# A change to a kernel

A Trainium2 kernel in raw Bass. Each change is traced through the code before it is run; then its result is given, and at the end why.

## The inputs

From the reference program:

~~~python
kernel_name = 'mk_metaformer_d1_conv_nchw256_r4_a75307'
~~~

The reference program's inputs, by name, type and shape:

~~~text
x: float32 [32, 64, 56, 56]
L0_conv_weight: float32 [64, 64, 3, 3]
L0_conv_gamma: float32 [64]
L0_conv_beta: float32 [64]
L0_ffn_Wr: float32 [64, 8]
L0_ffn_br: float32 [8]
L0_ffn_W1: float32 [8, 64, 64]
L0_ffn_b1: float32 [8, 64]
L0_ffn_g1: float32 [8, 64]
L0_ffn_be1: float32 [8, 64]
L0_ffn_m1: float32 [8, 64]
L0_ffn_v1: float32 [8, 64]
L0_ffn_W2: float32 [8, 64, 64]
L0_ffn_b2: float32 [8, 64]
L0_ffn_g2: float32 [8, 64]
L0_ffn_be2: float32 [8, 64]
L0_ffn_m2: float32 [8, 64]
L0_ffn_v2: float32 [8, 64]
L0_ffn_Wo: float32 [8, 64, 64]
L0_ffn_bo: float32 [8, 64]
~~~

## The kernel

This version passes the check below. Parts that the changes do not touch are left out, as marked.

~~~python
from contextlib import ExitStack
import concourse.bass as bass
from concourse import mybir
F32 = mybir.dt.float32
F32R = mybir.dt.float32r
F16 = mybir.dt.float16
BF16 = mybir.dt.bfloat16
I32 = mybir.dt.int32
ALU = mybir.AluOpType
ACT = mybir.ActivationFunctionType
AX = mybir.AxisListType
P = 128
B, C, H, W = 32, 64, 56, 56
E = 8
PAIRS = E // 2
RP = H // 2
KERNEL = 3
TAPS = KERNEL * KERNEL
GA = 4
KG = RP // GA
NA = KG * W
TWOS = B // 2
XRING = 2
SRING = 2
TILES = ((0, 0), (1, 1), (0, 1), (1, 0))
STEPS = 2
G = 4
BG = B // G
NG = BG * W
QUADS = E // 4
UNITS = G * QUADS
POINTS = 6
LN_EPS, BN1_EPS, BNF_EPS = 1e-5, 1e-5, 1e-3
EXP_MASK = 0x7F800000
SQRT2 = 2.0 ** 0.5
class Schedule:
    def __init__(self, t, x1, centre, power, var, root, square, inv, logits, gate, turn, wb):
        self.t, self.x1, self.centre, self.power = t, x1, centre, power
        self.var, self.root, self.square, self.inv = var, root, square, inv
        self.logits, self.gate, self.turn, self.wb = logits, gate, turn, wb
def metaformer_kernel(nc, x, cw, gamma, beta, Wr, br, W1, b1, g1, be1, m1, v1, W2, b2, g2, be2, m2, v2, Wo, bo, out):
    with ExitStack() as ctx:
        def sb(name, shape, dt, to=ctx):
            return to.enter_context(nc.sbuf_tensor(name, shape, dt))
        def sem(name):
            return ctx.enter_context(nc.semaphore(name))
# ... lines 47 to 51 left out
        to_half = sb("to_half", [C, 2, C], F32)
# ... lines 53 to 62 left out
        wr = sb("wr", [P, E], F32)
# ... lines 64 to 68 left out
        wT = sb("wT", [C, W], F32)
        bn = sb("bn", [P, 31], F32)
        SCALE, OFFSET, SW, OFFSET1 = bn[:, 0:1], bn[:, 1:2], bn[:, 2:3], bn[:, 16:17]
        OLD_MEAN, OLD, NEW, MEANS, MEAN, MINUS_MEAN = bn[:, 17:18], bn[:, 18:20], bn[:, 20:22], bn[:, 22:23], bn[:, 12:13], bn[:, 30:31]
# ... lines 73 to 94 left out
        t = sb("t", [P, G, NG], F32)
        xc = sb("xc", [P, 2, STEPS, 2, NG], F32)
        spread = sb("spread", [P, STEPS, 2, NG], F32)
        rs = sb("rs", [P, NG], F32)
        sq = sb("sq", [P, NG], F32)
        vareps = sb("vareps", [P, NG], F32)
        upper = sb("upper", [P, NG], F32)
        xin = sb("xin", [P, 2, B, W], F32)
        placed = sb("placed", [C, PAIRS * 2, W], F32)
        feat2 = sb("feat2", [P, 2, NG], F32)
        feat = sb("feat", [P, 2, W], F32)
        gate = sb("gate", [W, 2, E], F32)
        gate_e = sb("gate_e", [W, 2, E], F32)
        gate_s = sb("gate_s", [W, 2, 2], F32)
        wb = sb("wb", [P, 2, PAIRS, 2, W], F32)
        gconst = sb("gconst", [P, 2, W], F32)
        rs_rows = nc.dram_tensor("rs_rows", [2, 2, STEPS, 2, NG], F32).ap()
        ps = ctx.enter_context(nc.psum_tensor("ps", [P, 8, 512], F32))
        L1_BANKS, L2_BANKS, ACC_BANKS, FIRST_BANKS = 0, (2, 4), 6, (4, 0)
        s_cw = sem("s_cw")
        s_ffn = sem("s_ffn")
        s_w2 = sem("s_w2")
        s_const = sem("s_const")
        s_zero = sem("s_zero")
        s_dve = sem("s_dve")
        f_pool = sem("f_pool")
        f_act = sem("f_act")
        f_dve = sem("f_dve")
        s_act = sem("s_act")
        s_pe = sem("s_pe")
# ... lines 125 to 133 left out
        s_bn = sem("s_bn")
        x_loaded = [sem(f"x_loaded{p}") for p in range(STEPS)]
        t_done = sem("t_done")
        x1_done = sem("x1_done")
        centre_done = sem("centre_done")
        xc_kept = sem("xc_kept")
        xc_done = sem("xc_done")
        var_done = sem("var_done")
        var_read = sem("var_read")
        root_steps = sem("root_steps")
        root_done = sem("root_done")
        rs_done = sem("rs_done")
        d_rs = sem("d_rs")
        rs_kept = sem("rs_kept")
        first_spread = sem("first_spread")
        rb_loaded = [sem(f"rb_loaded{p}") for p in range(STEPS)]
        u_done = [sem(f"u_done{p}") for p in range(STEPS)]
        feat_done = sem("feat_done")
        logits_done = sem("logits_done")
        gate_sub = sem("gate_sub")
        gate_exp = sem("gate_exp")
        gate_done = sem("gate_done")
        logits_read = sem("logits_read")
        wT_full = sem("wT_full")
        wT_done = sem("wT_done")
        placed_done = sem("placed_done")
        wb_full = sem("wb_full")
        wb_done = sem("wb_done")
        g_full = sem("g_full")
        g_done = sem("g_done")
# ... lines 164 to 168 left out
        z2_full = [sem(f"z2_full{i}") for i in range(2)]
        v_done = [sem(f"v_done{i}") for i in range(2)]
        centre_free = sem("centre_free")
        logits_free = sem("logits_free")
# ... lines 173 to 182 left out
        RING2 = 2
        A_BANKS, CONV_BANKS = (0, 2), (4, 6)
        N_CW, N_W2, N_FFN = 4, 3, 29
        def xa_slot(m):
            return m % XRING
        N_XA = 64
        LATE = 2
        NEW_SHARE = LATE / TWOS
        FOLD_VAR = 3
        FOLD_ALL = 34
        HALVES = POINTS * UNITS
        STEADY = Schedule(
            t=(12, 15, 18, 21), x1=(20, 24, 26, 32), centre=(31, 43), power=(33, 45),
            var=52, root=54, square=57, inv=(60, 62), logits=87, gate=90, turn=93, wb=95)
        AHEAD = Schedule(
            t=(0, 0, 0, 0), x1=(0, 0, 0, 0), centre=(), power=(),
            var=3, root=3, square=3, inv=(3, 3), logits=5, gate=6, turn=7, wb=8)
        def places_at(when, h):
            return [g for g in range(len(when)) if when[g] == h]
        def body_of_chunks(chunk):
            for k in range(RP):
                chunk(k, k % 2, k == 0, min(RP - 1 - k, 2))
        def prep_point(prep, k, s, left, half):
            if left:
                prep(STEADY, k + 1, 1 - s, half + HALVES)
            if left > 1:
                prep(STEADY, k + 2, s, half)
        with nc.Block() as block:
            @block.sync
            def _(sp):
                for s in stored:
                    sp.sem_inc(s, 16)
                for h in range(2):
                    sp.dma_start(cwt[64 * h:64 * h + 64], cw).then_inc(s_cw, 16)
                    sp.dma_start(gb[64 * h:64 * h + 64, 0:1], gamma.rearrange("(c o) -> c o", o=1)).then_inc(s_cw, 16)
                def load_images(m):
                    if m >= XRING:
                        sp.wait_ge(a_centred, GA * (m - XRING) + GA)
                    for n in range(2):
                        for h in range(2):
                            xb = x[2 * m + (n ^ h), :, RP * h:RP * h + RP, :].rearrange("c k w -> c (k w)")
                            sp.dma_start(xa[64 * h:64 * h + 64, xa_slot(m), n].rearrange("p g e -> p (g e)"), xb).then_inc(s_xa[xa_slot(m)], 16)
                for m in range(TWOS):
                    load_images(m)
                def load_half(q, s, p):
                    images = slice(2 * BG * p, 2 * BG * p + 2 * BG)
                    for h in range(2):
                        sp.dma_start(xin[64 * h:64 * h + 64, s, images], x[images, :, RP * h + q, :].rearrange("b c w -> c b w")).then_inc(x_loaded[p], 16)
                sp.wait_ge(a_stats, 1)
                for q in range(2):
                    for p in range(STEPS):
                        if q:
                            sp.wait_ge(x_loaded[p], 32)
                        load_half(q, q, p)
                def spread_rs(q, s):
                    sp.wait_ge(rs_done, q + 1)
                    for i in range(2 * STEPS):
                        sp.dma_start(rs_rows[s, :, i // 2, i % 2], rs[32 * i:32 * i + 2, :]).then_inc(rs_kept, 16)
                    sp.wait_ge(rs_kept, 32 * STEPS * q)
                    for p in range(STEPS):
                        for h in range(2):
                            sp.dma_start(spread[64 * h:64 * h + 64, p],
                                         rs_rows[s, h, p:p + 1].broadcast_to([C, 2, NG])).then_inc(rb_loaded[p], 16)
                def store(k, g):
                    images = slice(BG * g, BG * g + BG)
                    sp.wait_ge(sum_done, G * k + g + 1)
                    for h in range(2):
                        sp.dma_start(out[images, :, RP * h + k, :].rearrange("b c w -> c b w"),
                                     o[64 * h:64 * h + 64, images]).then_inc(stored[g], 16)
                def chunk(k, s, first, left):
                    if left > 1:
                        sp.wait_ge(x1g_done, G * k + 2)
                        load_half(k + 2, s, 0)
                    if not first:
                        store(k - 1, G - 1)
                    if left > 1:
                        sp.wait_ge(x1g_done, G * k + G)
                        load_half(k + 2, s, 1)
                    if left:
                        spread_rs(k + 1, 1 - s)
                    for g in range(G - 1):
                        store(k, g)
                    if not left:
                        store(k, G - 1)
                body_of_chunks(chunk)
                for s in stored:
                    sp.wait_ge(s, 32 * RP + 16)
            @block.gpsimd
            def _(pool):
                for s, n in (*((u, 1) for u in u_done), (feat_done, 1)):
                    pool.sem_inc(s, n)
                nc.gpsimd.memset(ident[:], 0.0).then_inc(s_const, 1)
                nc.gpsimd.memset(halves[:], 0.0).then_inc(s_const, 1)
                nc.gpsimd.memset(ones64[:], 0.0)
# ... lines 277 to 292 left out
                for i, vec in enumerate((g1, v1, g2, v2)):
                    dma(rows[:, i, :], vec.rearrange("(o e) h -> o (e h)", o=1).broadcast_to([P, E * C])).then_inc(s_ffn, 16)
                for i, vec in enumerate((g1, v1, b1, m1, be1)):
                    dma(cols[:, i, 0, :], vec.rearrange("(q two) h -> (two h) q", two=2), allow_slow_non_contiguous=True).then_inc(s_ffn, 16)
                for i, vec in enumerate((g2, v2, b2, m2, be2)):
                    for hi in range(2):
                        dma(cols[64 * hi:64 * hi + 64, i, 1, :], vec.rearrange("(t n) h -> t h n", t=2)[hi], allow_slow_non_contiguous=True).then_inc(s_ffn, 16)
                for hi in range(2):
                    dma(wraw[64 * hi:64 * hi + 64], W1.rearrange("e d h -> d e h")).then_inc(s_ffn, 16)
                    dma(wo[64 * hi:64 * hi + 64], Wo.rearrange("(t n) h c -> t h n c", t=2)[hi]).then_inc(s_ffn, 16)
                dma(gb[0:64, 1:2], beta.rearrange("(c o) -> c o", o=1)).then_inc(s_ffn, 16)
                dma(gb[64:128, 1:2], beta.rearrange("(c o) -> c o", o=1)).then_inc(s_ffn, 16)
                for hi in range(2):
                    dma(brb[:, hi, :], br.rearrange("(o e) -> o e", o=1).broadcast_to([W, E])).then_inc(s_ffn, 16)
                dma(w2raw[:], W2.rearrange("(q two) h k -> (two h) q k", two=2)).then_inc(s_w2, 16)
                pool.wait_ge(s_zero, 2)
                for hi in range(2):
                    dma(wr[64 * hi:64 * hi + 64, :], Wr).then_inc(s_ffn, 16)
                    dma(expert_const[E * hi:E * hi + E, 64 * hi:64 * hi + 64], bo).then_inc(s_w2, 16)
                T = nc.gpsimd
                count = [0]
                def step(ins):
                    count[0] += 1
                    ins.then_inc(f_pool, 1)
                    pool.wait_ge(f_pool, count[0])
                def inverse_root(var, first):
                    step(T.tensor_tensor(var, var, first, ALU.mult))
                    step(T.tensor_tensor(var, var, first, ALU.mult))
                    step(T.tensor_scalar(var, var, -0.5, 1.5, ALU.mult, ALU.add))
                    step(T.tensor_tensor(first, first, var, ALU.mult))
                def row(i):
                    return rows[:, i, :]
                def col(i):
                    return cols[:, i].rearrange("p a q -> p (a q)")
# ... lines 327 to 355 left out
                def norm(q, s, p):
                    pool.wait_ge(rb_loaded[p], 32 * q)
                    nc.gpsimd.tensor_tensor(xc[:, s, p], xc[:, s, p], spread[:, p], ALU.mult).then_inc(u_done[p], 1)
                FEAT_STEPS = 3
                def feature(q, s):
                    for p in range(STEPS):
                        pool.wait_ge(u_done[p], q + 2)
                    pool.wait_ge(logits_done, q + 1)
                    nc.gpsimd.tensor_tensor(feat2[:], xc[:, s, 0], xc[:, s, 1], ALU.add).then_inc(p_feat, 1)
                    for n, half in enumerate((NG // 2, NG // 4)):
                        pool.wait_ge(p_feat, FEAT_STEPS * q - FEAT_STEPS + n + 1)
                        nc.gpsimd.tensor_tensor(feat2[:, :, 0:half], feat2[:, :, 0:half], feat2[:, :, half:2 * half], ALU.add).then_inc(p_feat, 1)
                    pool.wait_ge(p_feat, FEAT_STEPS * q)
                    nc.gpsimd.tensor_tensor(feat[:], feat2[:, :, 0:W], feat2[:, :, W:2 * W], ALU.add).then_inc(feat_done, 1)
                def add_const(k, s, g):
                    if g == 0:
                        pool.wait_ge(g_done, k + 1)
                    pool.wait_ge(stored[g], 32 * k + 16)
                    images = slice(BG * g, BG * g + BG)
                    nc.gpsimd.tensor_tensor(o[:, images, :], xin[:, s, images, :], gconst[:, s:s + 1, :].broadcast_to([P, BG, W]),
                                            ALU.add).then_inc(x1g_done, 1)
                def add_upper(k, g):
                    pool.wait_ge(upper_done, G * k + g + 2)
                    pool.wait_ge(out_done, G * k + g + 2)
                    og = o[:, BG * g:BG * g + BG, :].rearrange("p b w -> p (b w)")
                    nc.gpsimd.tensor_tensor(og, og, upper[:], ALU.add).then_inc(sum_done, 1)
                def chunk(k, s, first, left):
                    for g in range(G - 1):
                        add_const(k, s, g)
                    if not first:
                        add_upper(k - 1, G - 1)
                    add_const(k, s, G - 1)
                    add_upper(k, 0)
                    if left:
                        for p in range(STEPS):
                            norm(k + 1, 1 - s, p)
                        feature(k + 1, 1 - s)
                    add_upper(k, 1)
                    add_upper(k, 2)
                    if not left:
                        add_upper(k, G - 1)
                body_of_chunks(chunk)
            @block.tensor
            def _(pe):
# ... lines 400 to 407 left out
                last.then_inc(s_pe, 1)
                def centre_images(m, turn, slot, g):
                    if g == 0:
                        pe.wait_ge(s_xa[slot], N_XA * turn + N_XA)
                    pe.wait_ge(a_signed, GA * m + g + 1)
                    pe.sem_inc(a_free, 1)
                    for low, high in TILES:
                        rows_ = slice(64 * low, 64 * low + 64)
                        last = mm(ps[64 * high:64 * high + 64, A_BANKS[g % 2] + low, 0:NA], centre64[rows_, :],
                                  xa[rows_, slot, low ^ high, g, :], start=True, stop=True)
                    last.then_inc(a_centred, 1)
# ... lines 419 to 445 left out
                pe.wait_ge(a_stats, TWOS + 1)
                mm(ps[:, 0, 0:1], halves[:], MEANS, start=True, stop=True).then_inc(s_pe, 1)
                pe.wait_ge(a_stats, TWOS + 2)
                mm(ps[:, 0, 1:2], halves_old[:], SQUARES[:, 0:1], start=True, stop=False)
                mm(ps[:, 0, 1:2], halves_new[:], SQUARES[:, 1:2], start=False, stop=True).then_inc(s_pe, 1)
                def layer1(k, s, u, i):
                    unit, g, q = UNITS * k + u, u // QUADS, u % QUADS + QUADS * i
                    pe.wait_ge(u_done[g // 2], k + 2)
                    if i:
                        pe.wait_ge(h_done[0], unit + 1)
                    elif not (isinstance(k, int) and k == 0 and u == 0):
                        pe.wait_ge(h_done[1], unit)
                    pe.sem_inc(l1_free, 1)
                    for two in range(2):
                        for ab in range(2):
                            half = slice(64 * ab, 64 * ab + 64)
                            last = mm(ps[64 * two:64 * two + 64, L1_BANKS + ab, 0:NG], w1[half, P * q + C * two:P * q + C * two + C],
                                      xc[half, s, g // 2, ab ^ (g % 2), :], start=True, stop=True)
                    last.then_inc(z1_full[i], 1)
                def layer2(k, u, ab, first, left):
                    unit, Q = UNITS * k + u, u % QUADS
                    if ab == 0:
                        for i in range(2):
                            pe.wait_ge(h_done[i], unit + 1)
                    pe.wait_ge(v_done[ab], unit + 1)
                    if ab == 0 and u == 0:
                        pe.wait_ge(g_done, k + 1)
                    if ab == 0 and u == 1 and left:
                        pe.wait_ge(var_read, k + 2)
                    if ab == 0 and u == UNITS - 1 and left:
                        pe.wait_ge(logits_read, k + 2)
                    if ab == 1 and left > 1 and u in (5, 7):
                        pe.wait_ge(xc_kept, STEPS * k + 2 * STEPS + (1 if u == 5 else 2))
                    pe.sem_inc(l2_free, 1)
                    for low, i in ((0, 0), (1, 1), (0, 1), (1, 0)):
                        rows_ = slice(64 * low, 64 * low + 64)
                        last = mm(ps[64 * i:64 * i + 64, L2_BANKS[ab] + low, 0:NG], w2[rows_, Q + QUADS * i, :],
                                  h[rows_, u % 2, i, ab, :], start=True, stop=True)
                    last.then_inc(z2_full[ab], 1)
                def layer3(k, u, d):
                    unit, g, Q = UNITS * k + u, u // QUADS, u % QUADS
                    if d == 0:
                        for ab in range(2):
                            pe.wait_ge(v_done[ab], unit + 2)
                        if Q == 0:
                            pe.wait_ge(out_done, G * k + g + 1)
                            pe.wait_ge(upper_done, G * k + g + 1)
                        pe.sem_inc(l3_free, 1)
                    for low, par in ((0, 0), (1, 1), (0, 1), (1, 0)):
                        rows_ = slice(64 * low, 64 * low + 64)
                        last = mm(ps[64 * par:64 * par + 64, ACC_BANKS + low, 0:NG], wo[rows_, 2 * Q + d, :],
                                  v[rows_, u % 2, par ^ (g % 2), d, :], start=(Q == 0 and d == 0), stop=(Q == QUADS - 1 and d == 1))
                    if d:
                        last.then_inc(l3_done, 1)
                def prep(at, q, s, h):
                    Y, Z = L2_BANKS
                    for p in places_at(at.centre, h):
                        pe.wait_ge(x1_done, G * q + 2 * p + 2 + G)
                        if q == 1 and p == 0:
                            for n in range(STEPS):
                                pe.wait_ge(u_done[n], 2)
                        elif q == 1:
                            pe.wait_ge(xc_kept, STEPS + 1)
                        else:
                            pe.wait_ge(v_done[1], UNITS * (q - 2) + (5, 7)[p] + 1)
                        pe.sem_inc(centre_free, 1)
                        for low, high in ((0, 0), (1, 1), (0, 1), (1, 0)):
                            rows_ = slice(64 * low, 64 * low + 64)
                            g = 2 * p + (low ^ high)
                            last = mm(ps[64 * high:64 * high + 64, Z + low, 0:NG], centre64[rows_, :],
                                      xin[rows_, s, BG * g:BG * g + BG, :], start=True, stop=True)
                        last.then_inc(centre_done, 1)
                    if h == at.var:
                        pe.wait_ge(xc_done, STEPS * q + STEPS)
                        if at is STEADY:
                            pe.wait_ge(v_done[0], UNITS * (q - 1) + 2)
                        for i in range(2 * STEPS):
                            last = mm(ps[32 * i:32 * i + 32, Y, 0:NG], var_ones[:], spread[:, i // 2, i % 2, :], start=True, stop=True)
                        last.then_inc(var_done, 1)
                    if h == at.logits:
                        pe.wait_ge(feat_done, q + 2)
                        if at is STEADY:
                            pe.wait_ge(v_done[0], UNITS * (q - 1) + UNITS - 2 + 2)
                        pe.sem_inc(logits_free, 1)
                        for par in range(2):
                            for low in range(2):
                                rows_ = slice(64 * low, 64 * low + 64)
                                last = mm(ps[0:W, Y + low, E * par:E * par + E], feat[rows_, par, :], wr[rows_, :], start=True, stop=True)
                        last.then_inc(logits_done, 1)
                    if h == at.turn:
                        pe.wait_ge(gate_done, q + 1)
                        if at is STEADY:
                            pe.wait_ge(v_done[0], UNITS * (q - 1) + UNITS - 1 + 2)
                        pe.sem_inc(turn_free, 1)
                        mm(ps[0:C, Y, 0:W], gate_w[:], ident[0:C, 0:W], start=True, stop=True).then_inc(wT_full, 1)
                    if h == at.wb:
                        pe.wait_ge(placed_done, q + 1)
                        pe.wait_ge(wT_done, q + 1)
                        pe.sem_inc(wb_free, 1)
                        for hi in range(2):
                            last = mm(ps[64 * hi:64 * hi + 64, Y + 1, 0:NG], to_half[:, hi, :], placed[:].rearrange("p a w -> p (a w)"),
                                      start=True, stop=True)
                        last.then_inc(wb_full, 1)
                        for par in range(2):
                            last = mm(ps[64 * par:64 * par + 64, Y, 0:W], expert_const[:, 64 * par:64 * par + 64], wT[:], start=True, stop=True)
                        last.then_inc(g_full, 1)
                def chunk(k, s, first, left):
                    for u in range(UNITS):
                        following = (k, s, u + 1) if u + 1 < UNITS else (k + 1, 1 - s, 0)
                        before = (k, u - 1) if u else (k - 1, UNITS - 1)
                        some_follows = left or u + 1 < UNITS
                        some_before = u or not first
                        if some_follows:
                            layer1(*following, 0)
                        prep_point(prep, k, s, left, POINTS * u)
                        layer2(k, u, 0, first, left)
                        prep_point(prep, k, s, left, POINTS * u + 1)
                        if some_before:
                            layer3(*before, 0)
                        prep_point(prep, k, s, left, POINTS * u + 2)
                        if some_follows:
                            layer1(*following, 1)
                        prep_point(prep, k, s, left, POINTS * u + 3)
                        layer2(k, u, 1, first, left)
                        prep_point(prep, k, s, left, POINTS * u + 4)
                        if some_before:
                            layer3(*before, 1)
                        prep_point(prep, k, s, left, POINTS * u + 5)
                    if not left:
                        for d in range(2):
                            layer3(k, UNITS - 1, d)
                def first_centre(p):
                    pe.wait_ge(x1_done, 2 * p + 2 + G)
                    for low, high in TILES:
                        rows_ = slice(64 * low, 64 * low + 64)
                        g = 2 * p + (low ^ high)
                        last = mm(ps[64 * high:64 * high + 64, FIRST_BANKS[p] + low, 0:NG], centre64[rows_, :],
                                  xin[rows_, 0, BG * g:BG * g + BG, :], start=True, stop=True)
                    last.then_inc(centre_done, 1)
                def first_deviations():
                    pe.wait_ge(rs_done, 1)
                    pe.wait_ge(xc_kept, 1)
                    for xy in range(2):
                        for p, high in TILES:
                            rows_ = slice(64 * p, 64 * p + 64)
                            last = mm(ps[64 * high:64 * high + 64, L2_BANKS[xy] + p, 0:NG], pick[rows_, xy, high, :], rs[rows_, :],
                                      start=True, stop=True)
                    last.then_inc(first_spread, 1)
# ... lines 594 to 612 left out
            def _(act):
                for s, n in ((a_signed, 2), (a_kept, 2), (upper_done, 1)):
                    act.sem_inc(s, n)
                A = nc.scalar.activation
# ... lines 617 to 621 left out
                A(convw[:, 0:8].rearrange("p t c -> p (t c)"), ps[:, CONV_BANKS[1], :], ACT.Copy)
                A(convw[:, 8], ps[:, CONV_BANKS[1] + 1, 0:C], ACT.Copy).then_inc(s_act, 1)
                def sign_images(m, g):
                    if g == 0 and m >= SRING:
                        act.wait_ge(a_conv, GA * (m - SRING) + GA)
                    act.wait_ge(a_centred, GA * m + g + 1)
                    rows_ = sgn[:, m % SRING, 1:H + 1, 1:W + 1].rearrange("p (two k) w -> p two k w", two=2)
                    A(rows_[:, :, KG * g:KG * g + KG, :], ps[:, A_BANKS[g % 2]:A_BANKS[g % 2] + 2, 0:NA].rearrange("p a (k w) -> p a k w", w=W),
                      ACT.Sign).then_inc(a_signed, 1)
                def keep_images(m, g):
                    act.wait_ge(a_conv, GA * m + g + 1)
                    A(y[:, KG * g:KG * g + KG, 2 * m:2 * m + 2, :].rearrange("p k b w -> p b k w"),
                      ps[:, CONV_BANKS[g % 2]:CONV_BANKS[g % 2] + 2, 0:NA].rearrange("p b (k w) -> p b k w", w=W), ACT.Copy).then_inc(a_kept, 1)
                def fold_roots():
                    act.wait_ge(f_pool, FOLD_VAR)
                    count = 0
                    for var, first in ((rows[:, 1, :], tmp[:, 0, :]), (cols[:, 1], cols[:, 5]), (rows[:, 3, :], tmp[:, 1, :])):
                        A(first, var, ACT.Ln).then_inc(f_act, 1)
                        act.wait_ge(f_act, count + 1)
                        A(first, first, ACT.Exp, scale=-0.5).then_inc(f_act, 1)
                        count += 2
# ... lines 643 to 656 left out
                def layer1_out(k, u, i):
                    unit, q = UNITS * k + u, u % QUADS + QUADS * i
                    act.wait_ge(z1_full[i], unit + 1)
                    if not (isinstance(k, int) and k == 0 and u == 0):
                        act.wait_ge(z2_full[1], unit)
                    A(h[:, u % 2, i], ps[:, L1_BANKS:L1_BANKS + 2, 0:NG], ACT.Relu, bias=bias[:, 0, q:q + 1]).then_inc(h_done[i], 1)
                def take_upper(k, g):
                    act.wait_ge(l3_done, UNITS * k + QUADS * g + QUADS + RING2)
                    if not (isinstance(k, int) and k == 0 and g == 0):
                        act.wait_ge(sum_done, G * k + g)
                    A(upper[:], ps[:, ACC_BANKS + 1, 0:NG], ACT.Copy).then_inc(upper_done, 1)
                def prep(at, q, s, h):
                    Y, Z = L2_BANKS
                    if h == at.gate:
                        act.wait_ge(gate_sub, q + 1)
                        A(gate_e[:], gate[:], ACT.Exp).then_inc(gate_exp, 1)
                    for p in places_at(at.centre, h):
                        act.wait_ge(centre_done, STEPS * q + p + 1)
                        A(xc[:, s, p], ps[:, Z:Z + 2, 0:NG], ACT.Copy).then_inc(xc_kept, 1)
                    for p in places_at(at.power, h):
                        act.wait_ge(xc_kept, STEPS * q + p + 1)
                        act.wait_ge(u_done[p], q + 1)
                        A(spread[:, p], xc[:, s, p], ACT.Square).then_inc(xc_done, 1)
                    for g in places_at(at.t, h):
                        act.wait_ge(x1_done, G * q + g + 1)
                        yq = y[:, q, BG * g:BG * g + BG, :] if isinstance(q, int) else \
                            y[:, bass.ds(q, 1), BG * g:BG * g + BG, :].rearrange("p o b w -> p (o b) w")
                        A(t[:, g].rearrange("p (b w) -> p b w", w=W), yq, ACT.Relu, bias=OFFSET1, scale=SCALE).then_inc(t_done, 1)
                    if h == at.var:
                        act.wait_ge(var_done, q + 1)
                        A(rs[:], ps[:, Y, 0:NG], ACT.Ln, bias=LN_EPS).then_inc(root_steps, 1)
                        A(vareps[:], ps[:, Y, 0:NG], ACT.Copy, bias=LN_EPS).then_inc(var_read, 1)
                    if h == at.root:
                        act.wait_ge(root_steps, 2 * q + 1)
                        A(rs[:], rs[:], ACT.Exp, scale=-0.5).then_inc(root_steps, 1)
                    if h == at.square:
                        act.wait_ge(root_steps, 2 * q + 2)
                        A(sq[:], rs[:], ACT.Square).then_inc(root_done, 1)
                    if h == at.turn:
                        act.wait_ge(wT_full, q + 1)
                        act.wait_ge(placed_done, q + 1)
                        A(wT[0:2 * E, :], ps[0:2 * E, Y, 0:W], ACT.Copy).then_inc(wT_done, 1)
                    if h == at.wb:
                        act.wait_ge(wb_full, q + 1)
                        A(wb[:, s].rearrange("p a b w -> p (a b w)"), ps[:, Y + 1, 0:NG], ACT.Copy).then_inc(wb_done, 1)
                        act.wait_ge(g_full, q + 1)
                        A(gconst[:, s, :], ps[:, Y, 0:W], ACT.Copy, bias=-1.0).then_inc(g_done, 1)
                def chunk(k, s, first, left):
                    for u in range(UNITS):
                        following = (k, u + 1) if u + 1 < UNITS else (k + 1, 0)
                        if u == 1 and not first:
                            take_upper(k - 1, G - 1)
                        elif u > 1 and u % QUADS == 1:
                            take_upper(k, u // QUADS - 1)
                        for i in range(2):
                            if left or u + 1 < UNITS:
                                layer1_out(*following, i)
                            for p in range(POINTS // 2):
                                prep_point(prep, k, s, left, POINTS * u + POINTS // 2 * i + p)
                    if not left:
                        take_upper(k, G - 1)
                act.wait_ge(s_bn, 1)
                prep(AHEAD, 0, 0, 0)
                for p in range(STEPS):
                    act.wait_ge(centre_done, p + 1)
                    bank = FIRST_BANKS[p]
                    A(spread[:, p], ps[:, bank:bank + 2, 0:NG], ACT.Square).then_inc(xc_done, 1)
                prep(AHEAD, 0, 0, AHEAD.var)
                for h_ in STEADY.t:
                    prep(STEADY, 1, 1, h_)
# ... lines 727 to 737 left out
            def _(dve):
                V = nc.vector
# ... lines 740 to 747 left out
                def step(ins):
                    count[0] += 1
                    ins.then_inc(s_dve, 1)
                    dve.wait_ge(s_dve, count[0])
# ... lines 752 to 775 left out
                def image_stats(m, g):
                    dve.wait_ge(a_kept, GA * m + g + 3)
                    for b in range(2 * m, 2 * m + 2):
                        last = V.bn_stats(stats[:, b, g, :], y[:, KG * g:KG * g + KG, b, :])
                    if g == GA - 1:
                        last.then_inc(a_stats, 1)
# ... lines 782 to 787 left out
                def old_stats():
                    dve.wait_ge(a_stats, TWOS - LATE)
                    step(V.bn_aggr(OLD, stats[:, 0:2 * (TWOS - LATE)].rearrange("p b g s -> p (b g s)")))
                    step(V.tensor_scalar(OLD_MEAN, OLD[:, 0:1], 1.0 - NEW_SHARE, None, ALU.mult))
                    dve.wait_ge(s_ffn, 16 * N_FFN)
                    step(V.tensor_scalar(SW2, SW, SW, None, ALU.mult))
                    step(V.tensor_scalar(SWG, SW, gb[:, 0:1], None, ALU.mult))
                    step(V.tensor_scalar(BETA1, gb[:, 1:2], 1.0, None, ALU.add))
# ... lines 796 to 808 left out
                                                  op0=ALU.mult, op1=ALU.add)
                last.then_inc(a_stats, 1)
                step(V.tensor_scalar(MINUS_MEAN, MEAN, -1.0, None, ALU.mult))
                dve.wait_ge(s_pe, 3)
                V.tensor_scalar(bn[:, 10:11], ps[:, 0, 1:2], SW2, BN1_EPS, ALU.mult, ALU.add).then_inc(a_stats, 1)
                dve.wait_ge(s_act, 4)
                step(V.reciprocal(bn[:, 15:16], bn[:, 11:12]))
                step(V.tensor_scalar(SCALE, bn[:, 15:16], SWG, None, ALU.mult))
                V.scalar_tensor_tensor(out=OFFSET1, in0=MINUS_MEAN, scalar=SCALE, in1=BETA1, op0=ALU.mult, op1=ALU.add).then_inc(s_bn, 1)
                def layer2_out(k, s, u, ab):
                    unit, g, Q = UNITS * k + u, u // QUADS, u % QUADS
                    if u == 0 and ab == 0:
                        dve.wait_ge(wb_done, k + 1)
                    dve.wait_ge(z2_full[ab], unit + 2)
                    if ab == 0:
                        dve.wait_ge(l3_done, unit + 1)
                    par = ab ^ (g % 2)
                    for d in range(2):
                        n = 2 * Q + d
                        last = V.scalar_tensor_tensor(out=v[:, u % 2, ab, d, :].rearrange("p (b w) -> p b w", w=W),
                                                      in0=ps[:, L2_BANKS[ab] + d, 0:NG].rearrange("p (b w) -> p b w", w=W), scalar=negb2[:, n:n + 1],
                                                      in1=wb[:, s, n, par:par + 1, :].broadcast_to([P, BG, W]),
                                                      op0=ALU.max, op1=ALU.mult)
                    last.then_inc(v_done[ab], 1)
                def add_out(k, g):
                    dve.wait_ge(l3_done, UNITS * k + QUADS * g + QUADS + RING2)
                    dve.wait_ge(x1g_done, G * k + g + 1)
                    og = o[:, BG * g:BG * g + BG, :].rearrange("p b w -> p (b w)")
                    V.tensor_tensor(og, ps[:, ACC_BANKS, 0:NG], og, ALU.add).then_inc(out_done, 1)
                GATE_STEPS, RS_STEPS = 4, 2
                def prep(at, q, s, h):
                    Y, Z = L2_BANKS
                    for g in places_at(at.x1, h):
                        if g % 2 == 0:
                            dve.wait_ge(x_loaded[g // 2], 32 * q + 32)
                        dve.wait_ge(t_done, G * q + g + 1)
                        xg = xin[:, s, BG * g:BG * g + BG, :]
                        V.scalar_tensor_tensor(out=xg, in0=t[:, g].rearrange("p (b w) -> p b w", w=W), scalar=2.0, in1=xg,
                                               op0=ALU.min, op1=ALU.add).then_inc(x1_done, 1)
                    if h == at.inv[0]:
                        dve.wait_ge(root_done, q + 1)
                        dve.wait_ge(var_read, q + 1)
                        V.tensor_tensor(sq[:], vareps[:], sq[:], ALU.mult).then_inc(d_rs, 1)
                    if h == at.inv[1]:
                        dve.wait_ge(d_rs, RS_STEPS * q + 1)
                        V.tensor_scalar(sq[:], sq[:], -0.5, 1.5, ALU.mult, ALU.add).then_inc(d_rs, 1)
                        dve.wait_ge(d_rs, RS_STEPS * q + 2)
                        V.tensor_tensor(rs[:], rs[:], sq[:], ALU.mult).then_inc(rs_done, 1)
                    if h == at.logits:
                        dve.wait_ge(logits_done, q + 2)
                        lower, higher = (ps[0:W, Y + i, 0:2 * E] for i in range(2))
                        flat = gate[:].rearrange("p a e -> p (a e)")
                        V.tensor_tensor(flat, lower, brb[:].rearrange("p a e -> p (a e)"), ALU.add).then_inc(d_gate, 1)
                        dve.wait_ge(d_gate, GATE_STEPS * q + 1)
                        V.tensor_tensor(flat, higher, flat, ALU.add).then_inc(logits_read, 1)
                    if h == at.gate:
                        dve.wait_ge(logits_read, q + 1)
                        V.tensor_reduce(gate_s[:, :, 0:1], gate[:], AX.X, ALU.max).then_inc(d_gate, 1)
                        dve.wait_ge(d_gate, GATE_STEPS * q + 2)
                        V.tensor_tensor(gate[:], gate[:], gate_s[:, :, 0:1].broadcast_to([W, 2, E]), ALU.subtract).then_inc(gate_sub, 1)
                        dve.wait_ge(gate_exp, q + 1)
                        V.tensor_reduce(gate_s[:, :, 0:1], gate_e[:], AX.X, ALU.add).then_inc(d_gate, 1)
                        dve.wait_ge(d_gate, GATE_STEPS * q + 3)
                        V.reciprocal(gate_s[:, :, 1:2], gate_s[:, :, 0:1]).then_inc(d_gate, 1)
                        dve.wait_ge(d_gate, GATE_STEPS * q + 4)
                        V.tensor_tensor(gate_w[0:W, 0:2 * E].rearrange("p (a e) -> p a e", a=2), gate_e[:],
                                        gate_s[:, :, 1:2].broadcast_to([W, 2, E]), ALU.mult).then_inc(gate_done, 1)
                    if h == at.turn:
                        dve.wait_ge(wT_full, q + 1)
                        V.tensor_tensor(placed[:], ps[0:C, Y:Y + 1, 0:W].broadcast_to([C, 2 * PAIRS, W]),
                                        own_place[:].rearrange("p n a -> p (n a)").rearrange("p (j o) -> p j o", o=1).broadcast_to([C, 2 * PAIRS, W]),
                                        ALU.mult).then_inc(placed_done, 1)
                def chunk(k, s, first, left):
                    for u in range(UNITS):
                        if u == 1 and not first:
                            add_out(k - 1, G - 1)
                        elif u > 1 and u % QUADS == 1:
                            add_out(k, u // QUADS - 1)
                        prep_point(prep, k, s, left, POINTS * u)
                        layer2_out(k, s, u, 0)
                        for p in range(1, POINTS - 1):
                            prep_point(prep, k, s, left, POINTS * u + p)
                        layer2_out(k, s, u, 1)
                    if not left:
                        add_out(k, G - 1)
                prep(AHEAD, 0, 0, 0)
                for p in range(STEPS):
                    dve.wait_ge(xc_done, p + 1)
                    bank = FIRST_BANKS[p]
                    V.tensor_copy(xc[:, 0, p], ps[:, bank:bank + 2, 0:NG]).then_inc(xc_kept, 1)
                prep(AHEAD, 0, 0, AHEAD.var)
                dve.wait_ge(first_spread, 1)
                dve.wait_ge(xc_kept, STEPS)
                Y, Z = L2_BANKS
                for p in range(STEPS):
# ... lines 904 to 907 left out
                for half in (NG // 2, NG // 4):
                    step(V.tensor_tensor(feat2[:, :, 0:half], feat2[:, :, 0:half], feat2[:, :, half:2 * half], ALU.add))
                V.tensor_tensor(feat[:], feat2[:, :, 0:W], feat2[:, :, W:2 * W], ALU.add).then_inc(feat_done, 1)
                prep(STEADY, 1, 1, STEADY.x1[0])
                prep(AHEAD, 0, 0, AHEAD.logits)
# ... lines 913 to 920 left out
_INS = ["x", "L0_conv_weight", "L0_conv_gamma", "L0_conv_beta", "L0_ffn_Wr", "L0_ffn_br", "L0_ffn_W1", "L0_ffn_b1",
        "L0_ffn_g1", "L0_ffn_be1", "L0_ffn_m1", "L0_ffn_v1", "L0_ffn_W2", "L0_ffn_b2", "L0_ffn_g2", "L0_ffn_be2",
        "L0_ffn_m2", "L0_ffn_v2", "L0_ffn_Wo", "L0_ffn_bo"]
def kernel(**inputs):
# ... lines 925 to 929 left out
    for name in _INS:
        a = _np.ascontiguousarray(inputs[name])
        arrays[f"in_{name}"] = a
        args.append(nc.dram_tensor(f"in_{name}", a.shape, mybir.dt.from_np(a.dtype), kind="ExternalInput").ap())
    args.append(nc.dram_tensor("out", (B, C, H, W), F32, kind="ExternalOutput").ap())
# ... lines 935 to 938 left out
~~~

## The check

Each version is built for the chip and then run in the instruction-level simulator with its race detector on. The run must end, and the outputs must be finite and agree with the reference within bounds. A version can fail by a data race, a semaphore race, a deadlock, NaN or inf, wrong values, a read of memory that it has not written, or a refusal by the build. The simulator fills memory that was never written with NaN and refuses most reads of bytes that still belong to an earlier tile.

## Change 1, to the kernel above

~~~diff
--- before.py
+++ after.py
@@ -193,7 +193,7 @@
         HALVES = POINTS * UNITS
         STEADY = Schedule(
             t=(12, 15, 18, 21), x1=(20, 24, 26, 32), centre=(31, 43), power=(33, 45),
-            var=52, root=54, square=57, inv=(60, 62), logits=87, gate=90, turn=93, wb=95)
+            var=52, root=54, square=56, inv=(58, 60), logits=85, gate=86, turn=89, wb=94)
         AHEAD = Schedule(
             t=(0, 0, 0, 0), x1=(0, 0, 0, 0), centre=(), power=(),
             var=3, root=3, square=3, inv=(3, 3), logits=5, gate=6, turn=7, wb=8)
@@ -236,9 +236,9 @@
                         load_half(q, q, p)
                 def spread_rs(q, s):
                     sp.wait_ge(rs_done, q + 1)
-                    for i in range(2 * STEPS):
-                        sp.dma_start(rs_rows[s, :, i // 2, i % 2], rs[32 * i:32 * i + 2, :]).then_inc(rs_kept, 16)
-                    sp.wait_ge(rs_kept, 32 * STEPS * q)
+                    for h in range(2):
+                        sp.dma_start(rs_rows[s, h].rearrange("p i n -> (p i) n"), rs[h:h + 97:32, :]).then_inc(rs_kept, 16)
+                    sp.wait_ge(rs_kept, 32 * q)
                     for p in range(STEPS):
                         for h in range(2):
                             sp.dma_start(spread[64 * h:64 * h + 64, p],
@@ -472,8 +472,11 @@
                         pe.wait_ge(g_done, k + 1)
                     if ab == 0 and u == 1 and left:
                         pe.wait_ge(var_read, k + 2)
+                    if ab == 1 and u == UNITS - 2 and left:
+                        pe.wait_ge(logits_read, k + 2)
                     if ab == 0 and u == UNITS - 1 and left:
-                        pe.wait_ge(logits_read, k + 2)
+                        pe.wait_ge(wT_done, k + 2)
+                        pe.wait_ge(placed_done, k + 2)
                     if ab == 1 and left > 1 and u in (5, 7):
                         pe.wait_ge(xc_kept, STEPS * k + 2 * STEPS + (1 if u == 5 else 2))
                     pe.sem_inc(l2_free, 1)
@@ -524,23 +527,27 @@
                         last.then_inc(var_done, 1)
                     if h == at.logits:
                         pe.wait_ge(feat_done, q + 2)
+                        bank = Y
                         if at is STEADY:
-                            pe.wait_ge(v_done[0], UNITS * (q - 1) + UNITS - 2 + 2)
+                            pe.wait_ge(v_done[1], UNITS * (q - 1) + UNITS - 3 + 2)
+                            bank = Z
                         pe.sem_inc(logits_free, 1)
                         for par in range(2):
                             for low in range(2):
                                 rows_ = slice(64 * low, 64 * low + 64)
-                                last = mm(ps[0:W, Y + low, E * par:E * par + E], feat[rows_, par, :], wr[rows_, :], start=True, stop=True)
+                                last = mm(ps[0:W, bank + low, E * par:E * par + E], feat[rows_, par, :], wr[rows_, :], start=True, stop=True)
                         last.then_inc(logits_done, 1)
                     if h == at.turn:
                         pe.wait_ge(gate_done, q + 1)
                         if at is STEADY:
-                            pe.wait_ge(v_done[0], UNITS * (q - 1) + UNITS - 1 + 2)
+                            pe.wait_ge(v_done[0], UNITS * (q - 1) + UNITS - 2 + 2)
                         pe.sem_inc(turn_free, 1)
                         mm(ps[0:C, Y, 0:W], gate_w[:], ident[0:C, 0:W], start=True, stop=True).then_inc(wT_full, 1)
                     if h == at.wb:
                         pe.wait_ge(placed_done, q + 1)
                         pe.wait_ge(wT_done, q + 1)
+                        if at is STEADY:
+                            pe.wait_ge(v_done[0], UNITS * (q - 1) + UNITS - 1 + 2)
                         pe.sem_inc(wb_free, 1)
                         for hi in range(2):
                             last = mm(ps[64 * hi:64 * hi + 64, Y + 1, 0:NG], to_half[:, hi, :], placed[:].rearrange("p a w -> p (a w)"),
@@ -856,7 +863,8 @@
                         V.tensor_tensor(rs[:], rs[:], sq[:], ALU.mult).then_inc(rs_done, 1)
                     if h == at.logits:
                         dve.wait_ge(logits_done, q + 2)
-                        lower, higher = (ps[0:W, Y + i, 0:2 * E] for i in range(2))
+                        bank = Z if at is STEADY else Y
+                        lower, higher = (ps[0:W, bank + i, 0:2 * E] for i in range(2))
                         flat = gate[:].rearrange("p a e -> p (a e)")
                         V.tensor_tensor(flat, lower, brb[:].rearrange("p a e -> p (a e)"), ALU.add).then_inc(d_gate, 1)
                         dve.wait_ge(d_gate, GATE_STEPS * q + 1)
~~~

### Trace

1. Hunks in order.
 - STEADY: square 57→56, inv (60,62)→(58,60), logits 87→85, gate 90→86, turn 93→89, wb 95→94. Touches rs, sq, gate, placed, wT, wb through `prep` on PE, ACT and DVE.
 - `spread_rs`: four DMAs become two over `rs[h:h+97:32, :]`; rs_kept wait 64q→32q.
 - PE `layer2`: logits_read wait moves to ab == 1, u == 6; at u == 7, ab == 0 it waits for wT_done and placed_done at k + 2.
 - PE `prep`: steady logits go to Z (banks 4, 5) with a v_done[1] wait; the turn wait uses unit 6; wb gains a v_done[0] wait.
 - DVE `prep`: steady logits are read from Z.

2. `spread_rs`. Old: `rs_rows[s, :, i // 2, i % 2]` takes rs[32i + h] for h = 0, 1. New: h = 0 takes partitions 0, 32, 64, 96, and h = 1 takes 1, 33, 65, 97 (stop 98, below 128). `"p i n -> (p i) n"` gives row 2p + i, so rs_rows[s,h,p,i] = rs[32(2p+i)+h], as before. Both sides are 4 x 448. The one-row partition-step rule in the Trainium skill's SBUF page binds compute engines; this is a DMA whose partitions are in dim 0. Counts: calls run for q = 1..27, each adding 2 x 16 = 32, so call q ends at 32q. At q = 1 the wait is 32, at q = 27 it is 864. Every wait is the full total of both DMAs, so no partial sum can meet it.

3. Point numbering. E = 8, QUADS = 2, UNITS = 8, HALVES = 48. For q = k + 1 a point h is reached at half = h − 48, with u = half // 6 and p = half % 6:
 - square 56 → half 8: u 1, p 2
 - inv 58, 60 → halves 10, 12: u 1 p 4; u 2 p 0
 - logits 85 → half 37: u 6, p 1
 - gate 86 → half 38: u 6, p 2
 - turn 89 → half 41: u 6, p 5
 - wb 94 → half 46: u 7, p 4
 
 Old turn 93 was half 45: u 7, p 3.

4. Square and inv. ACT runs var at u 0 p 4, root at u 1 p 0 and square at u 1 p 2, with root_steps waits 2q + 1 and 2q + 2. DVE inv[0] waits for root_done and var_read at q + 1, then d_rs 2q + 1 and 2q + 2. The chain is intact at the earlier points; DVE visits p 4 and p 0.

5. Does the logits matmul overwrite live Z data? PE reaches it at u 6 p 1, between layer2(6,0) and layer2(6,1). The last Z user is layer2(5,1). `layer2` waits `v_done[ab], unit + 1` for the preceding unit's output, so output of unit n brings v_done to n + 2. The new wait, 8(q−1) + 5 + 2, is therefore layer2_out(5,1) complete. The centre for k + 2, p 0 ran at half 31 (u 5 p 1), and layer2(5,1) waited for its xc_kept. Next Z writer: layer2(6,1), which waits logits_read k + 2. AHEAD gives 1 and q = k + 1 gives k + 2, so the bank is read before reuse. The centre p 1 at half 43 needs v_done[1] of unit 6, later still. Z is safe. The DVE reads select the same bank, each `tensor_tensor` having one PSUM input.

6. Can feat_done hold the earlier logits up for ever? Pool's `feature(k+1)` follows `add_upper(k, 0)`, which needs ACT's take_upper and DVE's add_out, both at u 3, and rb_loaded, which follows rs_done from DVE's u 2. Nothing there needs PE past u 3. Closed.

7. Gate at u 6 p 2. DVE reduces and waits gate_exp; ACT reaches gate in its i = 0 group (p 0..2), after layer1_out(7,0), whose layer1 PE issued at the start of u 6. gate_done then reaches q + 1. PE's turn at u 6 p 5 waits that and v_done[0] for unit 6, already produced by DVE before its p 1. wT_full is raised.

8. Who consumes the turn? ACT: `act.wait_ge(placed_done, q + 1)` before the wT copy. DVE: `if h == at.turn:` makes placed and increments placed_done. Does every engine visit half 41, p = 5?
 - PE calls `prep_point` for POINTS * u through POINTS * u + 5: yes.
 - ACT: `POINTS * u + POINTS // 2 * i + p` with i 0..1, p 0..2 gives 0..5: yes.
 - DVE: `prep_point(..., POINTS * u)` gives 0, then `for p in range(1, POINTS - 1):` gives 1, 2, 3, 4. After layer2_out(u, 1) there is no further point. So p = 5 is never visited.
 
 For u = 6, DVE visits halves 36..40; for u = 7, 42..46. Half 41 is skipped. The other call, `prep(STEADY, k + 2, s, half)`, passes half 0..47 and cannot equal 89.

9. Follow k = 0, q = 1. The only increment of placed_done is in DVE's turn branch. The printed AHEAD setup accounts for q = 0's value 1. In chunk 0, DVE passes from point 40 to layer2_out(6,1), and then to u = 7 without the branch. ACT at u 6 p 5 waits placed_done ≥ 2. PE at u 7 reaches `layer2(7, 0)` with `pe.wait_ge(wT_done, k + 2)` and `pe.wait_ge(placed_done, k + 2)`: both 2, neither reached. DVE finishes its u 7 p 0 and stops in layer2_out(7,0), waiting for z2_full[0], which PE has not issued. ACT stands before wT_done. Pool and SP run out of work behind them. No engine can move. Lines 913 to 920 are left out, but DVE's `chunk` and `prep` are printed whole, and the schedule drives turn only through them.

10. Remaining places. The wb wait for v_done[0] of unit 7 sits at u 7 p 4, after layer2(7,0); it would be satisfiable, but PE never gets there. The old Y hand-over through logits_read is replaced by the wT_done and placed_done waits, which are exactly the ones that stay short.

11. Weighing. The DMA rewrite and the Z move hold up. The skipped DVE point is certain in the first chunk on every schedule: placed_done stays at 1 where 2 is needed. No access before it was found unordered. A deadlock is the forecast.

Verdict before the run: it deadlocks (chance of passing: 3 in 100).

### Result

The version deadlocked.

~~~text
DeadlockException: Deadlock detected!
simulate(): machine quiescent with 6 timeline(s) still parked — deadlock:
  The program has branches, so an instruction said to be still to come may never run.
  Core 0: ACT is stuck at I-13438 (Activation, kernel.py:705): placed_done (Sem149) is 1 and must be >= 2. Everything found on this core that adds to it has run; DVE I-16273 (TensorTensor, kernel.py:886) is the last in program order.
  Core 0: PL is stuck at I-1030 (EventSemaphore, just before kernel.py:381): upper_done (Sem173) is 3 and must be >= 4. ACT I-13441 (Activation, kernel.py:674) would add 1, but comes 2 instructions after I-13438, where ACT is stuck; 109 more instructions would add to it.
  Core 0: PE is stuck at I-3154 (EventSemaphore, just before kernel.py:485): wT_done (Sem148) is 1 and must be >= 2. ACT I-13438 (Activation, kernel.py:705) would add 1, but ACT is stuck at it; 26 more instructions would add to it.
  Core 0: SP is stuck at I-170 (DMACopy, kernel.py:250): sum_done (Sem175) is 2 and must be >= 3. PL I-1031 (TensorTensor, kernel.py:381) would add 1, but comes 1 instruction after I-1030, where PL is stuck; 109 more instructions would add to it.
  Core 0: DVE is stuck at I-16367 (EventSemaphore, just before kernel.py:835): z2_full0 (Sem161) is 8 and must be >= 9. PE I-3158 (Matmult, kernel.py:485) would add 1, but comes 4 instructions after I-3154, where PE is stuck; 216 more instructions would add to it.
~~~

## Trying a fix

Steps 8 and 9 found it: `turn=89` is half 41, p 5, which DVE never visits, so placed_done (Sem149) stays 1 below 2, stopping ACT. A repair needs a turn point that all three engines visit; 88 (u 6, p 4) keeps the turn before `layer2(7, 0)`. DVE's other points are visited.

~~~diff
--- before.py
+++ after.py
@@ -194,5 +194,5 @@
         STEADY = Schedule(
             t=(12, 15, 18, 21), x1=(20, 24, 26, 32), centre=(31, 43), power=(33, 45),
-            var=52, root=54, square=56, inv=(58, 60), logits=85, gate=86, turn=89, wb=94)
+            var=52, root=54, square=56, inv=(58, 60), logits=85, gate=86, turn=88, wb=94)
         AHEAD = Schedule(
             t=(0, 0, 0, 0), x1=(0, 0, 0, 0), centre=(), power=(),
~~~

At u 6 p 4 PE needs gate_done from DVE's p 2 and v_done[0] of unit 6, both earlier in DVE's order. DVE then makes `placed`, ACT copies wT, and both waits of `layer2(7, 0)` are met. DVE now holds layer2_out(6,1) behind wT_full, but PE's turn does not need that output. The remaining risk is an ordering fault in the Z move or the two-DMA spread, which the deadlock hid; it looks small. Chance of passing: 88 in 100.

The patched version passed the check.

The run confirms that half 40, at u 6 p 4, gives DVE, ACT and PE a shared turn, and it found no second fault, with the patched version not run on a chip. It cures the fault. The turn comes one point before the one chosen, and DVE does it ahead of `layer2_out(k, s, u, 1)`. A sixth point after that call in DVE's `chunk` would also have given DVE half 41; that version was not run. The two-DMA spread and the Z move passed only together.

## Why change 1 failed

The deciding rule comes from the code: a wait needs an increment that the program issues. Before the change, turn 93 was half 45, at u 7 p 3, which lies inside DVE's `for p in range(1, POINTS - 1):`. A chip would hang too, since the count cannot be met; the Trainium skill's page on debugging hangs lists unsatisfiable semaphore waits among the causes. On a chip: not run.

The trace in hindsight. Step 8 decided it, by counting DVE's points, and step 9 rightly predicted where ACT, PE and DVE would park.

Step 9 is false where it says "Pool and SP run out of work": both are parked on waits, with work left.

Step 9 also says "The printed AHEAD setup accounts for q = 0's value 1". DVE's printed calls stop at `prep(AHEAD, 0, 0, AHEAD.logits)`; the `turn` call is not among them, so this rested on left-out lines. The reported value 1 settles it.

The deadlocked run reached the hunks of steps 2 and 5 only for q = 1, since PE had passed its logits_read wait at u 6 and stood at `layer2(7, 0)`; it left their orderings in later chunks untested. The patched version keeps those hunks and passes with the race detector on, which bears out both steps in the simulator.

To carry over. When a schedule point is renumbered, reduce it to (u, p) and check that each engine with a branch on it, above all the one that increments what others await, visits that p in its own loop.
